# A change to a kernel

A Trainium2 kernel in raw Bass. Each change is traced through the code before it is run; then its result is given, and at the end why.

## The inputs

From the reference program:

~~~python
kernel_name = 'mk_adaln_d1_jaxref_r8_85358e'
_drawn_inputs = setup_inputs
def setup_inputs(seed: int=0):
    np.random.seed(seed)
    _w = jnp.asarray
    def _L0_attn_setup():
        import jax, jax.numpy as jnp
        import numpy as np
        B, T, D = (4, 256, 128)
        key = jax.random.key(seed)
        kx, kq, kk, kv = jax.random.split(key, 4)
        scale = 1.0 / np.sqrt(D)
        return {'x': jax.random.normal(kx, (B, T, D), dtype=jnp.float32), 'Wq': jax.random.normal(kq, (D, D), dtype=jnp.float32) * scale, 'Wk': jax.random.normal(kk, (D, D), dtype=jnp.float32) * scale, 'Wv': jax.random.normal(kv, (D, D), dtype=jnp.float32) * scale}
    _L0_attn_in = _L0_attn_setup()
    def _L0_ffn_setup():
        import jax, jax.numpy as jnp
        import numpy as np
        D = 128
        H = 256
        E = 8
        TOP_K = 2
        N_SHARED = 1
        B, S = (2, 128)
        key = jax.random.key(seed)
        ks = jax.random.split(key, 12)
        sc = 0.02
        return {'hidden': jax.random.normal(ks[0], (B, S, D), jnp.float32), 'router_w': jax.random.normal(ks[1], (D, E), jnp.float32) * sc, 'router_b': jnp.zeros((E,), jnp.float32), 'sw1': jax.random.normal(ks[2], (D, H), jnp.float32) * sc, 'sb1': jnp.zeros((H,), jnp.float32), 'sw2': jax.random.normal(ks[3], (H, D), jnp.float32) * sc, 'sb2': jnp.zeros((D,), jnp.float32), 'rw1': jax.random.normal(ks[4], (E, D, H), jnp.float32) * sc, 'rb1': jnp.zeros((E, H), jnp.float32), 'rw2': jax.random.normal(ks[5], (E, H, D), jnp.float32) * sc, 'rb2': jnp.zeros((E, D), jnp.float32)}
    _L0_ffn_in = _L0_ffn_setup()
    _L0_c = _w((lambda *s: np.random.randn(*s).astype(np.float32) * 0.05)(4, 128))
    _L0_wmod = _w((lambda *s: np.random.randn(*s).astype(np.float32) * 0.05)(128, 6 * 128) * 128 ** (-0.5))
    _d = {'L0_attn_x': _L0_attn_in['x'], 'L0_attn_Wq': _L0_attn_in['Wq'], 'L0_attn_Wk': _L0_attn_in['Wk'], 'L0_attn_Wv': _L0_attn_in['Wv'], 'L0_ffn_router_w': _L0_ffn_in['router_w'], 'L0_ffn_router_b': _L0_ffn_in['router_b'], 'L0_ffn_sw1': _L0_ffn_in['sw1'], 'L0_ffn_sb1': _L0_ffn_in['sb1'], 'L0_ffn_sw2': _L0_ffn_in['sw2'], 'L0_ffn_sb2': _L0_ffn_in['sb2'], 'L0_ffn_rw1': _L0_ffn_in['rw1'], 'L0_ffn_rb1': _L0_ffn_in['rb1'], 'L0_ffn_rw2': _L0_ffn_in['rw2'], 'L0_ffn_rb2': _L0_ffn_in['rb2'], 'L0_c': _L0_c, 'L0_wmod': _L0_wmod}
    _x0 = _d['L0_attn_x']
    _d['L0_attn_x'] = jax.random.normal(jax.random.fold_in(jax.random.key(seed), 1), (4, 512, 128), dtype=_x0.dtype)
    del _x0
    return _d
def setup_inputs(seed=0):
    import zlib
    import numpy as np
    out = dict(_drawn_inputs(seed))
    spreads = {'L0_ffn_router_b': (0.0, 0.8),
     'L0_ffn_sb1': (0.0, 0.8),
     'L0_ffn_sb2': (0.0, 0.287),
     'L0_ffn_rb1': (0.0, 0.8),
     'L0_ffn_rb2': (0.0, 0.8)}
    factors = {'L0_ffn_router_w': 8.0,
     'L0_ffn_sw1': 6.067,
     'L0_ffn_sw2': 5.556,
     'L0_ffn_rw1': 8.0,
     'L0_ffn_rw2': 8.0}
    for name, (base, spread) in spreads.items():
        noise = np.random.default_rng([zlib.crc32(name.encode()), seed]).standard_normal(out[name].shape)
        drawn = base * np.exp(spread * noise) if base else spread * noise
        out[name] = jnp.asarray(drawn.astype(out[name].dtype))
    for name, factor in factors.items():
        out[name] = (out[name] * factor).astype(out[name].dtype)
    return out
~~~

## The kernel

This version passes the check below. Parts that the changes do not touch are left out, as marked.

~~~python
import concourse.bass as bass
from concourse import mybir
from contextlib import ExitStack
import math
F32 = mybir.dt.float32
F32R = mybir.dt.float32r
ALU = mybir.AluOpType
ACT = mybir.ActivationFunctionType
AX = mybir.AxisListType
P = 128
EPS = 1e-5
def adaln_attention_moe(nc, x, early, late, router_b, w1, w2, rb2, out):
    B, S, D = x.shape
    T = S // P
    E = rb2.shape[0]
    NE = E + 1
    HC = w1.shape[2] // P
    NK = NE * HC
    assert D == P and S == 512 and w1.shape[1] == NE
    SCALE = float(D) ** -0.5
    HB = 2
    HT = T // HB
# ... lines 23 to 34 stand in the diff
            return ctx.enter_context(nc.sbuf_tensor(name, shape, dt))
        def sem(name):
            return ctx.enter_context(nc.semaphore(name))
        def full(t):
            return t.bitcast(F32)
        early_sb = sb("early_sb", [P, early.shape[1]])
        late_sb = sb("late_sb", [P, late.shape[1]])
        c_t = early_sb[:, 0:B]
        wmod = early_sb[:, B:B + 6 * D].rearrange("p (m n) -> p m n", m=6)
        o = 0
        wq = late_sb[:, o:o + D]; o += D
        wk = late_sb[:, o:o + D]; o += D
        wv = late_sb[:, o:o + D]; o += D
        router_w = late_sb[:, o:o + E]; o += E
        b1 = late_sb[:, o:o + NK].rearrange("p (e c) -> p e c", c=HC); o += NK
# ... lines 50 to 55 left out
        order = sb("order", [P, E])
# ... lines 57 to 89 left out
        x1_sb = sb("x1_sb", [P, B, T, D])
        stats = sb("stats", [P, 2, B, T, 6])
        mv = sb("mv", [P, 2, B, T, 2])
        ve = sb("ve", [P, 2, B, T])
        rstd = sb("rstd", [P, 2, B, T])
        n_sb = sb("n_sb", [P, B, T, D])
        ht = sb("ht", [P, S])[:]
        ht_hi = sb("ht_hi", [P, 2, S], F32R)
        ht_lo = sb("ht_lo", [P, 2, S], F32R)
        q_hi = sb("q_hi", [P, 2, S], F32R)
        q_lo = sb("q_lo", [P, 2, S], F32R)
        nmax = sb("nmax", [P, B, T])
        rsum = sb("rsum", [P, B, T])
        rinv = sb("rinv", [P, B, T])
        n_mid = sb("n_mid", [P, T, D])
        p_sb = sb("p_sb", [P, T, S])
        pt_sb = sb("pt_sb", [P, HB, T, HT * P])
# ... lines 107 to 124 stand in the diff
        wb_even = sb("wb_even", [P, E, S])
        wb = (wb_even, w_sb[:, 0:E * S].rearrange("p (e s) -> p e s", e=E))
        wt_dram = nc.dram_tensor("wt_dram", [B, E, S], F32).ap()
        h2 = sb("h2", [P, 2, S])
        h2_hi = sb("h2_hi", [P, B, S], F32R)
        h2_lo = sb("h2_lo", [P, B, S], F32R)
        SL = 4
        act_sb = p_sb
        t_sb = pt_sb[:].rearrange("p a k q -> p (a k q)").rearrange("p (a s) -> p a s", a=SL)
        t_hi = sb("t_hi", [P, SL, S], F32R)
        t_lo = sb("t_lo", [P, SL, S], F32R)
        out_sb = x_sb[:, 0:2]
        y_sb = x_sb[:, 2:4].rearrange("p b t d -> p b (t d)")
        bank = [ctx.enter_context(nc.psum_tensor(f"bank{i}", [P, 512], F32)) for i in range(8)]
        s_ps, t_ps = bank[0:2], bank[2:4]
        a_ps, q_ps, c_ps, o_ps = bank[4:8]
# ... lines 141 to 146 stand in the diff
        small_in = sem("small_in")
        w1_in = sem("w1_in")
        w2_in = sem("w2_in")
        stored = [sem(f"stored{i}") for i in range(2)]
        stored_last = sem("stored_last")
        consts_ready = sem("consts_ready")
        silu_exp_ready = sem("silu_exp_ready")
        silu_steps = sem("silu_steps")
        modulation_mm = sem("modulation_mm")
        cols_ready = sem("cols_ready")
        cols1_ready = sem("cols1_ready")
        g_cols_steps = sem("g_cols_steps")
        wv_ga_ready = sem("wv_ga_ready")
        wv_ga_transposed = sem("wv_ga_transposed")
        wvt_ga_ready = sem("wvt_ga_ready")
# ... lines 162 to 196 left out
        var_eps2_ready = sem("var_eps2_ready")
        rstd2_ready = sem("rstd2_ready")
        n2_ready = sem("n2_ready")
        n2_transposed = sem("n2_transposed")
        h2_ready = sem("h2_ready")
        h2_hi_ready = sem("h2_hi_ready")
        h2_lo_ready = sem("h2_lo_ready")
        router_mm = sem("router_mm")
        logits_ready = sem("logits_ready")
        route_steps_done = sem("route_steps_done")
# ... lines 207 to 209 left out
        wst_ready = sem("wst_ready")
        wst_transposed = sem("wst_transposed")
        wt_rows_ready = sem("wt_rows_ready")
        wt_t_ready = sem("wt_t_ready")
# ... lines 214 to 223 left out
        out_ready = sem("out_ready")
        block = ctx.enter_context(nc.Block())
        def q_pieces(b):
            return ((q_ps[:, 0:P], slice(0, P)), (c_ps[:, P:S], slice(P, S))) if b == 0 else ((q_ps[:], slice(0, S)),)
# ... lines 228 to 233 left out
        def _(sp):
# ... lines 235 to 238 left out
            sp.dma_start(late_sb[:], late).then_inc(late_in, 16)
# ... lines 240 to 246 left out
            sp.dma_start(rb_sb[:], router_b.to_broadcast([P, E])).then_inc(small_in, 16)
            def spread_weights(b):
                sp.wait_ge(wt_rows_ready, b + 1)
                sp.dma_start(wt_dram[b], wt_rows[WHOLE:WHOLE + E, b % 2]).then_inc(wt_stored, 16)
# ... lines 251 to 253 left out
                for e in range(1, NE):
# ... lines 255 to 258 left out
                    sp.dma_start(wb[b % 2][:, e - 1], wt_dram[b, e - 1:e].to_broadcast([P, S])).then_inc(wb_in[e], 16)
            def store(b):
                sp.wait_ge(out_ready, b + 1)
                sp.dma_start(out[b].rearrange("(p t) d -> p t d", t=T), out_sb[:, b % 2]).then_inc(stored[b % 2], 16)
            def store_half(h):
                ts = slice(h * HT, (h + 1) * HT)
                sp.wait_ge(out_ready, B + h)
# ... lines 266 to 270 left out
            for h in range(HB):
# ... lines 272 to 274 left out
            sp.wait_ge(stored_last, 16 * HB)
        @block.gpsimd
        def _(pool):
            pool.memset(half[:], -0.5).then_inc(consts_ready, 1)
            pool.memset(ident[:], 0.0).then_inc(consts_ready, 1)
            for e in range(E):
                i = pool.memset(order[:, e:e + 1], float(E - e))
            i.then_inc(consts_ready, 1)
            pool.memset(wst[:], 0.0).then_inc(consts_ready, 1)
# ... lines 284 to 288 left out
            def rsqrt_var(n, b, ves, rss):
                pool.wait_ge(ves, b + 1)
                pool.tensor_tensor(rstd[:, n, b], ve[:, n, b], half[:], ALU.pow).then_inc(rss, 1)
                pool.wait_ge(rss, b + 1)
            def norm1(b):
                rsqrt_var(0, b, var_eps1_ready, rstd1_ready)
# ... lines 295 to 297 left out
            def normalise(n, b, src, readers, read, dst, done):
                pool.tensor_tensor(n_mid[:], src[:, b], mv[:, n, b, :, 0:1].to_broadcast([P, T, D]), ALU.subtract).then_inc(centred, 1)
# ... lines 300 to 302 left out
                pool.tensor_tensor(dst, n_mid[:], rstd[:, n, b, :, None].to_broadcast([P, T, D]), ALU.mult).then_inc(done, 1)
            def norm2(b):
                rsqrt_var(1, b, var_eps2_ready, rstd2_ready)
                normalise(1, b, x1_sb, (n2_transposed,), b, n2_sb[:], n2_ready)
            def add_vrow(b):
                pool.wait_ge(vrow_ready, 1)
                pool.wait_ge(n_ready, b + 1)
                pool.tensor_tensor(x_sb[:, b], x_sb[:, b], vrow[:, b:b + 1].to_broadcast([P, T, D]), ALU.add).then_inc(vrow_added, 1)
            def router_exp(b):
                pool.wait_ge(logits_less_max_ready, b + 1)
                pool.tensor_tensor(ex[:, b], euler[:], le[:, b], ALU.pow).then_inc(router_exp_ready, 1)
            def h2_split_lo(b):
                pool.wait_ge(h2_hi_ready, b + 1)
                pool.tensor_tensor(h2_lo[:, b], h2[:, b % 2], full(h2_hi[:, b]), ALU.subtract).then_inc(h2_lo_ready, 1)
            def weights_lo(e):
                pool.wait_ge(w_hi_ready, e + 1)
                pool.tensor_tensor(w1_lo[:, e], w1_sb[:, e], full(w1_hi[:, e]), ALU.subtract)
                pool.tensor_tensor(w2_lo[:, e], w2_sb[:, e], full(w2_hi[:, e]), ALU.subtract).then_inc(w_lo_ready, 1)
# ... lines 321 to 324 left out
            pool.tensor_tensor(wv_ga[:], wv[:, None].to_broadcast([P, B, D]), ga[:, :, None].to_broadcast([P, B, D]),
                               ALU.mult).then_inc(wv_ga_ready, 1)
            for u in range(U):
                b, first = u // HB, u % HB == 0
                if first and b:
                    add_vrow(b - 1)
                if u == U - 2:
                    h2_split_lo(0)
                    norm2(1)
                if u == U - 1:
                    add_vrow(B - 1)
                if not first and b + 2 < B:
                    norm1(b + 2)
                if u == 1:
                    pool.wait_ge(wvt_ga_ready, 1)
                    pool.wait_ge(cols1_ready, 1)
                    pool.tensor_tensor(wvg[:], wvt_ga[:], ca1[:, :, None].to_broadcast([P, B, D]), ALU.mult).then_inc(wvg_ready, 1)
                if u == U - 3:
                    norm2(0)
                if u >= 3:
# ... lines 345 to 354 stand in the diff
            act.wait_ge(early_in, 16)
            act.activation(silu_e[:], c_t, ACT.Exp, scale=-1.0).then_inc(silu_exp_ready, 1)
            def ht_make(b):
                act.wait_ge(n_transposed, b + 1)
                if b == 0:
                    act.wait_ge(cols1_ready, 1)
                else:
                    act.wait_ge(ht_lo_ready, b)
                    act.wait_ge(ht_hi_ready, b)
                act.activation(ht, a_ps[:], ACT.Identity, scale=ca1[:, b:b + 1], bias=cols[:, SA, b:b + 1]).then_inc(ht_ready, 1)
                act.wait_ge(ht_ready, b + 1)
                if b >= 2:
                    act.wait_ge(scores_ready, T * (b - 1))
                    act.wait_ge(ht_lo_ready, b - 1)
# ... lines 369 to 395 left out
            def h2_make(b):
                act.wait_ge(n2_transposed, b + 1)
                act.wait_ge(cols1_ready, 2)
                if b >= 2:
                    act.wait_ge(h2_lo_ready, b - 1)
                    act.wait_ge(router_mm, b - 1)
                act.activation(h2[:, b % 2], a_ps[:], ACT.Identity, scale=cb1[:, b:b + 1], bias=cols[:, SB, b:b + 1]).then_inc(h2_ready, 1)
                act.wait_ge(h2_ready, b + 1)
                act.activation(h2_hi[:, b], h2[:, b % 2], ACT.Copy).then_inc(h2_hi_ready, 1)
            def weights_hi(e):
                if e == 0:
                    act.wait_ge(w1_in, 16)
                    act.wait_ge(w2_in, 16)
                act.activation(w1_hi[:, e], w1_sb[:, e], ACT.Copy)
                act.activation(w2_hi[:, e], w2_sb[:, e], ACT.Copy).then_inc(w_hi_ready, 1)
            def router_exp(b):
                act.wait_ge(logits_less_max_ready, b + 1)
                act.activation(ex[:, b], le[:, b], ACT.Exp).then_inc(router_exp_ready, 1)
            ht_make(0)
            q_split_hi(0)
            ht_make(1)
            for u in range(U + 1):
                b, first = u // HB, u % HB == 0
                for i in range(HT):
                    if i == 0 and first and 0 < b < B - 1:
# ... lines 421 to 438 stand in the diff
                if u == 1:
                    act.wait_ge(vrow_mm, 1)
                    act.activation(vrow[:], c_ps[:].rearrange("p (b d) -> p b d", b=B), ACT.Copy).then_inc(vrow_ready, 1)
                if 2 <= u < U:
                    for e in range(NE * (u - 2) // (U - 2), NE * (u - 1) // (U - 2)):
                        weights_hi(e)
            def gelus(K):
                b, k = divmod(K, NK)
                act.wait_ge(hidden_ready, K + 1)
                if K >= SL:
                    if (K - SL) % NK < HC:
                        act.wait_ge(t_hi_ready, K - SL + 1)
                        act.wait_ge(t_lo_ready, K - SL + 1)
                    else:
# ... lines 453 to 459 left out
                    act.wait_ge(weighed_ready, weighed(K))
                if K >= SL:
                    act.wait_ge(accumulated, K - SL + 1)
                    act.wait_ge(t_lo_ready, K - SL + 1)
                src = act_sb if k < HC else t_sb
                act.activation(t_hi[:, K % SL], src[:, K % SL], ACT.Copy).then_inc(t_hi_ready, 1)
            def weight_rows(b):
                act.wait_ge(wst_transposed, b + 1)
                if b >= 2:
                    act.wait_ge(wt_stored, 16 * (b - 1))
                act.activation(wt_rows[WHOLE:, b % 2], a_ps[WHOLE:WHOLE + E, :], ACT.Copy).then_inc(wt_rows_ready, 1)
            def y_evac(b, cs=slice(0, S)):
                act.wait_ge(accumulated, (b + 1) * NK)
                if b >= 2:
# ... lines 474 to 481 stand in the diff
            for K in range(B * NK):
                b, k = divmod(K, NK)
                if 2 <= K + 1 < B * NK:
                    gelus(K + 1)
                for late, when in H2_LATE:
                    if K == when + 2:
                        h2_make(late)
                split_hi(K)
                if b + 1 < B and k == WT_AT[b > 0] + 2:
                    weight_rows(b + 1)
                if b and k == 2:
                    y_evac(b - 1)
            for h in range(HB):
                y_evac(B - 1, slice(h * HT * P, (h + 1) * HT * P))
        @block.vector
        def _(dve):
# ... lines 498 to 501 left out
            def layer_mean_var(n, b, sts, mvs, ves):
                dve.wait_ge(sts, (b + 1) * (1 if n == 0 else HB))
                for t in range(T):
                    i = dve.bn_aggr(mv[:, n, b, t], stats[:, n, b, t])
                i.then_inc(mvs, 1)
                dve.wait_ge(mvs, b + 1)
                dve.tensor_scalar(ve[:, n, b], mv[:, n, b, :, 1], EPS, None, ALU.add).then_inc(ves, 1)
# ... lines 509 to 512 left out
            def norm1(b, t0, t1):
                dve.wait_ge(rstd1_ready, b + 1)
                for t in range(t0, t1):
                    i = dve.tensor_scalar(n_sb[:, b, t], x_sb[:, b, t], mv[:, 0, b, t, 0:1], rstd[:, 0, b, t:t + 1],
                                          ALU.subtract, ALU.mult)
                if t1 == T:
                    i.then_inc(n_ready, 1)
            def ht_split_lo(b):
# ... lines 521 to 523 left out
                dve.tensor_tensor(ht_lo[:, b % 2], ht, full(ht_hi[:, b % 2]), ALU.subtract).then_inc(ht_lo_ready, 1)
            def q_split_lo(b, n=0):
# ... lines 526 to 529 left out
                dve.tensor_tensor(q_lo[:, b % 2, cs], ps, full(q_hi[:, b % 2, cs]), ALU.subtract).then_inc(q_lo_ready, 1)
            def row_max(n):
                dve.wait_ge(scores_ready, n + 1)
                dve.tensor_reduce(nmax[:, n // T, n % T:n % T + 1], s_ps[n % 2][:], AX.X, ALU.max, negate=True).then_inc(row_max_ready, 1)
            def row_sums(u):
                b, t0 = u // HB, HT * (u % HB)
                dve.wait_ge(probs_ready, HT * (u + 1))
                dve.reciprocal(rinv[:, b, t0:t0 + HT], rsum[:, b, t0:t0 + HT]).then_inc(rinv_ready, 1)
            def residual(u):
                b, t0 = u // HB, HT * (u % HB)
                dve.wait_ge(rinv_ready, u + 1)
                dve.wait_ge(attention_ready, u + 1)
                dve.wait_ge(vrow_added, b + 1)
                for t in range(t0, t0 + HT):
                    i = dve.scalar_tensor_tensor(x1_sb[:, b, t], o_ps[:, (t - t0) * D:(t - t0 + 1) * D], rinv[:, b, t:t + 1],
                                                 x_sb[:, b, t], ALU.mult, ALU.add)
                i.then_inc(x1_ready, 1)
            def stats2(u):
                b, t0 = u // HB, HT * (u % HB)
                dve.wait_ge(x1_ready, u + 1)
# ... lines 550 to 555 stand in the diff
                    dve.wait_ge(small_in, 64)
                dve.tensor_tensor(lg[:, b], q_ps[:, b * T * E:(b + 1) * T * E].rearrange("p (t e) -> p t e", t=T),
                                  rb_sb[:, None, :].to_broadcast([P, T, E]), ALU.add).then_inc(logits_ready, 1)
                dve.wait_ge(logits_ready, b + 1)
                dve.tensor_reduce(lmax[:, b], lg[:, b], AX.X, ALU.max).then_inc(logit_max_ready, 1)
                dve.wait_ge(logit_max_ready, b + 1)
                dve.tensor_tensor(le[:, b], lg[:, b], lmax[:, b, :, None].to_broadcast([P, T, E]), ALU.subtract).then_inc(logits_less_max_ready, 1)
            def router_steps(b):
                count = [ROUTE_STEPS * b]
                def step(make, *args):
                    if count[0]:
                        dve.wait_ge(route_steps_done, count[0])
                    make(*args).then_inc(route_steps_done, 1)
                    count[0] += 1
# ... lines 570 to 607 stand in the diff
                if b >= 2:
                    dve.wait_ge(accumulated, (b - 1) * NK)
                dve.tensor_copy(wt_t[:, b % 2], a_ps[0:KW, :]).then_inc(wt_t_ready, 1)
            stats1(0)
            dve.wait_ge(silu_exp_ready, 1)
            dve.tensor_scalar(silu_d[:], silu_e[:], 1.0, None, ALU.add).then_inc(silu_steps, 1)
            dve.wait_ge(silu_steps, 1)
            dve.reciprocal(silu_r[:], silu_d[:]).then_inc(silu_steps, 1)
            dve.wait_ge(silu_steps, 2)
            dve.tensor_tensor(silu_s[:], silu_r[:], c_t, ALU.mult).then_inc(silu_steps, 1)
            norm1(0, 0, T)
            dve.wait_ge(modulation_mm, 1)
            dve.tensor_copy(cols[:, SA:CA + 1], t_ps[0][:, 0:2 * B].rearrange("p (m b) -> p m b", m=2)).then_inc(cols_ready, 1)
            dve.wait_ge(cols_ready, 1)
            dve.tensor_scalar(ca1[:], cols[:, CA], 1.0, None, ALU.add).then_inc(cols1_ready, 1)
            stats1(1)
            dve.wait_ge(g_ready, 1)
            dve.tensor_scalar(g_f[:], q_ps[:, 0:D], SCALE, None, ALU.mult).then_inc(g_split_steps, 1)
# ... lines 626 to 628 left out
            dve.tensor_tensor(g_lo[:], g_f[:], full(g_hi[:]), ALU.subtract).then_inc(g_split_steps, 1)
# ... lines 630 to 634 left out
            dve.tensor_scalar(g_sign[:], cols[:, GA:GB + 1], 0.0, 2.0, ALU.is_ge, ALU.mult).then_inc(g_cols_steps, 1)
            dve.tensor_scalar(cb1[:], cols[:, CB], 1.0, None, ALU.add).then_inc(cols1_ready, 1)
            norm1(1, 1, 2)
            dve.wait_ge(g_cols_steps, 1)
            dve.tensor_scalar(g_unit[:], g_sign[:], -1.0, None, ALU.add).then_inc(g_cols_steps, 1)
            norm1(1, 2, 3)
            dve.wait_ge(g_cols_steps, 2)
            dve.tensor_tensor(g_abs[:], g_unit[:], cols[:, GA:GB + 1], ALU.mult).then_inc(g_cols_steps, 1)
            norm1(1, 3, T)
            dve.wait_ge(g_cols_steps, 3)
            dve.scalar_tensor_tensor(g_cols[:], g_abs[:], 0.25, g_unit[:], ALU.max, ALU.mult).then_inc(g_cols_steps, 1)
# ... lines 646 to 649 left out
            dve.tensor_copy(sa_c[:], cols[:, SA, :, None].to_broadcast([P, B, P])).then_inc(sa_c_ready, 1)
            dve.wait_ge(g_cols_steps, 4)
            dve.tensor_scalar(gbb2[:], gb, sb2, None, ALU.mult).then_inc(g_cols_steps, 1)
            layer_mean_var(0, 2, stats1_ready, mean_var1_ready, var_eps1_ready)
            def set_up(u):
                if u == 0:
                    ht_split_lo(1)
                if u == 3:
# ... lines 658 to 660 left out
                    dve.tensor_copy(rb2_st[0:64], full(rb2_hi[0:64]))
                    dve.tensor_tensor(rb2_st[64:KW], rb2_sb[64:KW], full(rb2_hi[64:KW]), ALU.subtract).then_inc(rb2_steps, 1)
            route = router_steps(0)
            def route_on(n):
                for _ in range(n):
                    next(route)
            for u in range(U + 1):
                b, first = u // HB, u % HB == 0
                if u < U:
                    row_max(HT * u)
                    if u == U - 2:
                        router_logits(0)
                    if u == U - 1:
                        route_on(ROUTE_ATTENTION[1])
                    if u >= 3:
                        row_sums(u - 3)
                    row_max(HT * u + 1)
                else:
                    row_sums(u - 3)
                if u:
                    if not first and b + 1 < B:
# ... lines 682 to 689 stand in the diff
                if not first and b + 3 < B:
                    stats1(b + 3)
                if u < U:
                    set_up(u)
                if u == U - 2:
# ... lines 695 to 700 stand in the diff
            stats2(U - 2)
            def weigh(K):
                b, k = divmod(K, NK)
                if k < HC:
                    return
                e = k // HC
                dve.wait_ge(gelu_ready, K + 1)
                dve.wait_ge(wb_in[e], 16 * (b + 1))
                if K >= SL:
                    dve.wait_ge(t_hi_ready, K - SL + 1)
                    dve.wait_ge(t_lo_ready, K - SL + 1)
                elif K == HC:
                    dve.wait_ge(context_ready, U)
                dve.tensor_tensor(t_sb[:, K % SL], act_sb[:, K % SL], wb[b % 2][:, e - 1], ALU.mult).then_inc(weighed_ready, 1)
            def split_lo(K):
# ... lines 716 to 720 left out
                dve.tensor_tensor(t_lo[:, K % SL], src[:, K % SL], full(t_hi[:, K % SL]), ALU.subtract).then_inc(t_lo_ready, 1)
            def output(b):
# ... lines 723 to 725 left out
                dve.tensor_tensor(out_sb[:, b % 2].rearrange("p t d -> p (t d)"), a_ps[:],
                                  x1_sb[:, b].rearrange("p t d -> p (t d)"), ALU.add).then_inc(out_ready, 1)
            def output_half(h):
                ts = slice(h * HT, (h + 1) * HT)
                dve.wait_ge(y_transposed, B + h)
                if h == 0 and B > 2:
                    dve.wait_ge(stored[(B - 1) % 2], 16 * ((B - 1) // 2))
                dve.tensor_tensor(out_sb[:, (B - 1) % 2, ts], y_last_ps[h][:, 0:HT * P].rearrange("p (t d) -> p t d", t=HT),
                                  x1_sb[:, B - 1, ts], ALU.add).then_inc(out_ready, 1)
            weights_t(0)
            split_lo(0)
            residual(U - 1)
            stats2(U - 1)
            for K in range(B * NK):
                b, k = divmod(K, NK)
# ... lines 741 to 760 stand in the diff
                output_half(h)
        @block.tensor
        def _(pe):
            def product(ps, lhs, rhs, start=True, stop=True):
                pe.matmul(ps, lhs[0], rhs[0], start=start, stop=False)
                pe.matmul(ps, lhs[0], rhs[1], start=False, stop=False)
                return pe.matmul(ps, lhs[1], rhs[0], start=False, stop=stop)
            def n_transposes(b):
                pe.wait_ge(n_ready, b + 1)
                if b == 0:
                    pe.wait_ge(consts_ready, 7)
                else:
                    pe.wait_ge(ht_ready, b)
                for t in range(T):
                    i = pe.transpose(a_ps[:, t * P:(t + 1) * P], n_sb[:, b, t], ident[:])
# ... lines 776 to 803 left out
            def context(u):
                b = u // HB
                pe.wait_ge(n_ready, b + 1)
                pe.wait_ge(pt_ready, HT * (u + 1))
                if u:
                    pe.wait_ge(ct_ready, u)
                else:
                    pe.wait_ge(vrow_ready, 1)
                for k in range(T):
                    i = pe.matmul(c_ps[:, 0:HT * P], n_sb[:, b, k], pt_sb[:, u % 2, k], start=(k == 0), stop=(k == T - 1))
                i.then_inc(context_ready, 1)
            def project_out(u):
                b = u // HB
                pe.wait_ge(ct_ready, u + 1)
                if u == 0:
                    pe.wait_ge(wvg_ready, 1)
                else:
                    pe.wait_ge(x1_ready, u)
                for t in range(HT):
                    i = pe.matmul(o_ps[:, t * D:(t + 1) * D], ct[:, t * P:(t + 1) * P], wvg[:, b], start=True, stop=True)
                i.then_inc(attention_ready, 1)
            def n2_transposes(b):
                pe.wait_ge(n2_ready, b + 1)
                pe.wait_ge(ht_ready, B)
                if b:
                    pe.wait_ge(h2_ready, b)
                if b >= 2:
                    pe.wait_ge(wt_t_ready, 1)
                for t in range(T):
                    i = pe.transpose(a_ps[:, t * P:(t + 1) * P], n2_sb[:, t], ident[:])
                i.then_inc(n2_transposed, 1)
            def router(b):
                pe.wait_ge(h2_ready, b + 1)
                if b == 0:
                    pe.wait_ge(q_lo_ready, B + 1)
                for t in range(T):
                    i = pe.matmul(q_ps[:, (b * T + t) * E:(b * T + t + 1) * E], h2[:, b % 2, t * P:(t + 1) * P], router_w, start=True, stop=True)
                i.then_inc(router_mm, 1)
            def w_transposes(b):
                pe.wait_ge(wst_ready, b + 1)
                pe.wait_ge(h2_ready, B - 2 if b == 0 else B)
                if b:
                    pe.wait_ge(wt_t_ready, b)
                if b >= 2:
                    pe.wait_ge(out_ready, b - 1)
                for t in range(T):
                    i = pe.transpose(a_ps[0:WHOLE + E, t * P:(t + 1) * P], wst[:, t], ident[:])
                i.then_inc(wst_transposed, 1)
            def modulation(ps, parts):
                for n, m in enumerate(parts):
                    i = pe.matmul(ps[:, n * B:(n + 1) * B], wmod[:, IN_WMOD[m]], silu_s[:], start=True, stop=True)
                i.then_inc(modulation_mm, 1)
            pe.wait_ge(silu_steps, 3)
            modulation(t_ps[0], (SA, CA))
            n_transposes(0)
            pe.wait_ge(late_in, 16)
            pe.matmul(q_ps[:, 0:D], wq, wk, start=True, stop=True).then_inc(g_ready, 1)
            modulation(t_ps[1], (SB, CB, GA, GB))
            q_project(0)
            n_transposes(1)
            for u in range(U + 1):
                b, first = u // HB, u % HB == 0
                for i in range(HT):
                    if i == 0 and first and 0 < b < B - 1:
                        n_transposes(b + 1)
                    if u < U:
                        scores(HT * u + i)
                    if u:
                        p_transposes(HT * (u - 1) + i)
                    if i == 0 and not first and b + 1 < B:
# ... lines 874 to 881 stand in the diff
                        i = pe.transpose(o_ps[:, n * D:(n + 1) * D], wv_ga[:, n], ident[:])
                    i.then_inc(wv_ga_transposed, 1)
                if u == 1:
                    pe.wait_ge(wvt_ga_ready, 1)
                    pe.wait_ge(sa_c_ready, 1)
                    for n in range(B):
                        i = pe.matmul(c_ps[:, n * D:(n + 1) * D], sa_c[:, n], wvt_ga[:, n], start=True, stop=True)
# ... lines 889 to 898 stand in the diff
                if k == 0:
                    pe.wait_ge(h2_hi_ready, b + 1)
                    pe.wait_ge(h2_lo_ready, b + 1)
                if b == 0 and c == 0:
                    pe.wait_ge(w_lo_ready, e + 1)
                if K < 2:
                    pe.wait_ge(probs_ready, T * B - 1 + K)
                elif K < AHEAD:
                    pe.wait_ge(pt_ready, T * B - 3 + K)
                else:
                    pe.wait_ge(gelu_ready, K - AHEAD + 1)
                cs = slice(c * P, (c + 1) * P)
                product(hid_ps[K % AHEAD][:], (w1_hi[:, e, cs], w1_lo[:, e, cs]), (h2_hi[:, b], h2_lo[:, b])).then_inc(hidden_ready, 1)
            def accumulate(K):
                b, k = divmod(K, NK)
                e, c = divmod(k, HC)
                if K == 0:
                    pe.wait_ge(ct_ready, U)
                if k == 0 and b == 1:
                    pe.wait_ge(x1_ready, U)
# ... lines 919 to 926 left out
            def expert_bias(b):
                pe.wait_ge(wt_t_ready, b + 1)
# ... lines 929 to 931 left out
            def y_transposes(b):
                pe.wait_ge(y_ready, b + 1)
                pe.wait_ge(wt_t_ready, min(b + 2, B))
                if b:
                    pe.wait_ge(out_ready, b)
                for t in range(T):
                    i = pe.transpose(a_ps[:, t * P:(t + 1) * P], y_sb[:, b % 2, t * P:(t + 1) * P], ident[:])
                i.then_inc(y_transposed, 1)
            def y_transposes_half(h):
                pe.wait_ge(y_ready, B + h)
                pe.wait_ge(out_ready, B - 1)
                pe.wait_ge(logits_ready, B)
                for t in range(HT):
                    n = h * HT + t
# ... lines 946 to 951 stand in the diff
            context(U - 1)
            hidden(2)
            hidden(3)
            project_out(U - 1)
            for K in range(B * NK):
                b, k = divmod(K, NK)
                n = K + AHEAD
                if n < B * NK:
                    hidden(n)
                if b + 1 < B and k == WT_AT[b > 0]:
                    w_transposes(b + 1)
                for late, when in H2_LATE:
                    if K == when:
                        n2_transposes(late)
                for late, when in LOGITS_LATE:
                    if K == when:
                        router(late)
# ... lines 969 to 973 left out
            for h in range(HB):
                y_transposes_half(h)
def kernel(L0_attn_x, L0_attn_Wq, L0_attn_Wk, L0_attn_Wv, L0_ffn_router_w, L0_ffn_router_b, L0_ffn_sw1, L0_ffn_sb1,
# ... lines 977 to 981 left out
    E, D, H = f(L0_ffn_rw1).shape
# ... lines 983 to 987 left out
    late = np.concatenate([f(L0_attn_Wq), f(L0_attn_Wk), f(L0_attn_Wv), f(L0_ffn_router_w),
                           b1.reshape(P, -1), f(L0_ffn_sb2)[:, None]], axis=1)
    arrays = {
        "x": f(L0_attn_x), "early": early, "late": late, "router_b": f(L0_ffn_router_b)[None],
# ... lines 992 to 995 left out
    args = [nc.dram_tensor(n, a.shape, mybir.dt.from_np(a.dtype), kind="ExternalInput").ap() for n, a in arrays.items()]
# ... lines 997 to 1000 left out
~~~

## The check

Each version is built for the chip and then run in the instruction-level simulator with its race detector on. The run must end, and the outputs must be finite and agree with the reference within bounds. A version can fail by a data race, a semaphore race, a deadlock, NaN or inf, wrong values, a read of memory that it has not written, or a refusal by the build. The simulator fills memory that was never written with NaN and refuses most reads of bytes that still belong to an earlier tile.

## Change 1, to the kernel above

~~~diff
--- before.py
+++ after.py
@@ -23,12 +23,14 @@
     U = B * HB
     KW = 64 + E
     WHOLE = 96
-    H2_LATE = ((B - 2, 1), (B - 1, 5))
-    LOGITS_LATE = ((B - 2, 4), (B - 1, 8))
+    H2_LATE = ((B - 2, 1), (B - 1, 29))
+    LOGITS_LATE = ((B - 2, 4), (B - 1, 33))
+    NORM2_LAST = 24
+    H2_LO_LATE = ((B - 2, 19), (B - 1, 35))
     AHEAD = 4
     ROUTE_STEPS = 18
     ROUTE_ATTENTION = (7, 6)
-    ROUTE_AT = (3, 0)
+    ROUTE_PASSAGE = 6
     WT_AT = (12, 12)
     with ExitStack() as ctx:
         def sb(name, shape, dt=F32):
@@ -107,18 +109,12 @@
         ct = sb("ct", [P, HT * P])
         n2_sb = sb("n2_sb", [P, T, D])
         lg = sb("lg", [P, B, T, E])
-        lmax = sb("lmax", [P, B, T])
         le = sb("le", [P, B, T, E])
         ex = sb("ex", [P, B, T, E])
-        es = sb("es", [P, T])
-        er = sb("er", [P, T])
-        pr = sb("pr", [P, T, E])
-        pr_left = sb("pr_left", [P, T, E])
-        top = sb("top", [P, T])
-        is_top = sb("is_top", [P, T, E])
-        first_of = sb("first_of", [P, T])
-        chosen = sb("chosen", [P, 2, T, E])
-        wt = sb("wt", [P, T, E])
+        es = sb("es", [P, T])[:]
+        top = sb("top", [P, T])[:]
+        first_of = sb("first_of", [P, T])[:]
+        chosen_first = sb("chosen_first", [P, T, E])[:]
         wst = sb("wst", [P, T, WHOLE + E])
         wt_t = sb("wt_t", [KW, 2, S], F32R)
         wt_rows = sb("wt_rows", [WHOLE + E, 2, S])
@@ -141,6 +137,17 @@
         hid_ps = bank[0:AHEAD]
         acc_ps = bank[6:8]
         y_last_ps = (a_ps, q_ps)
+        def in_q_bank(n, width, count):
+            o = (B + n) * T * E
+            t = q_ps[:, o:o + count * width]
+            return t.rearrange("p (n w) -> p n w", n=count)
+        pr = in_q_bank(0, E, T)
+        pr_left = in_q_bank(1, E, T)
+        is_top = in_q_bank(2, E, T)
+        chosen = (chosen_first, in_q_bank(3, E, T))
+        wt = in_q_bank(4, E, T)
+        er = in_q_bank(5, T, 1)[:, 0]
+        lmax = in_q_bank(6, T, B)
         early_in = sem("early_in")
         x_in = [sem(f"x_in{b}") for b in range(B)]
         late_in = sem("late_in")
@@ -345,10 +352,9 @@
                     for e in range(NE * (u - 3) // (U - 3), NE * (u - 2) // (U - 3)):
                         weights_lo(e)
             h2_split_lo(1)
-            norm2(B - 2)
-            norm2(B - 1)
             for b in range(2, B):
-                h2_split_lo(b)
+                rsqrt_var(1, b, var_eps2_ready, rstd2_ready)
+            for b in range(2, B):
                 router_exp(b)
         @block.scalar
         def _(act):
@@ -421,18 +427,16 @@
                         ht_make(b + 1)
                     if u:
                         pt_evict(HT * (u - 1) + i)
-                    if i == 1 and u == U - 1:
-                        h2_make(1)
                     if i == 0 and not first and b + 1 < B:
                         q_split_hi(b + 1)
                     if u < U:
                         exps(HT * u + i)
                     if i == 0 and u == U - 2:
                         router_exp(0)
-                if u == U - 3:
-                    h2_make(0)
                 if u >= 2:
                     c_evict(u - 2)
+                if u in (U - 3, U - 1):
+                    h2_make((u - U + 3) // HB)
                 if u == 0:
                     act.wait_ge(wv_ga_transposed, 1)
                     act.activation(wvt_ga[:], o_ps[:].rearrange("p (b d) -> p b d", b=B), ACT.Copy).then_inc(wvt_ga_ready, 1)
@@ -474,8 +478,8 @@
                     act.wait_ge(y_transposed, b - 1)
                 act.activation(y_sb[:, b % 2, cs], acc_ps[b % 2][:, cs], ACT.Identity, scale=gb[:, b:b + 1],
                                bias=gbb2[:, b:b + 1]).then_inc(y_ready, 1)
+            weight_rows(0)
             router_exp(1)
-            weight_rows(0)
             gelus(0)
             gelus(1)
             c_evict(U - 1)
@@ -550,6 +554,16 @@
                 layer_stats(1, b, x1_sb, stats2_ready, t0, t0 + HT)
                 if u % HB == HB - 1:
                     layer_mean_var(1, b, stats2_ready, mean_var2_ready, var_eps2_ready)
+            def norm2(b, t):
+                if t == 0:
+                    dve.wait_ge(rstd2_ready, b + 1)
+                    dve.wait_ge(n2_transposed, b)
+                i = dve.tensor_scalar(n2_sb[:, t], x1_sb[:, b, t], mv[:, 1, b, t, 0:1], rstd[:, 1, b, t:t + 1], ALU.subtract, ALU.mult)
+                if t == T - 1:
+                    i.then_inc(n2_ready, 1)
+            def h2_split_lo(b):
+                dve.wait_ge(h2_hi_ready, b + 1)
+                dve.tensor_tensor(h2_lo[:, b], h2[:, b % 2], full(h2_hi[:, b]), ALU.subtract).then_inc(h2_lo_ready, 1)
             def router_logits(b):
                 dve.wait_ge(router_mm, b + 1)
                 if b == 0:
@@ -570,38 +584,38 @@
                 def by_token(a):
                     return a[:, :, None].to_broadcast([P, T, E])
                 dve.wait_ge(router_exp_ready, b + 1)
-                step(dve.tensor_reduce, es[:], ex[:, b], AX.X, ALU.add)
+                step(dve.tensor_reduce, es, ex[:, b], AX.X, ALU.add)
                 yield
-                step(dve.reciprocal, er[:], es[:])
+                step(dve.reciprocal, er, es)
                 yield
-                step(dve.tensor_tensor, pr[:], ex[:, b], by_token(er), ALU.mult)
+                step(dve.tensor_tensor, pr, ex[:, b], by_token(er), ALU.mult)
                 yield
                 for n, left in enumerate((pr, pr_left)):
-                    step(dve.tensor_reduce, top[:], left[:], AX.X, ALU.max)
+                    step(dve.tensor_reduce, top, left, AX.X, ALU.max)
                     yield
-                    step(dve.tensor_tensor, is_top[:], left[:], by_token(top), ALU.is_ge)
+                    step(dve.tensor_tensor, is_top, left, by_token(top), ALU.is_ge)
                     yield
-                    step(dve.tensor_tensor, is_top[:], is_top[:], order[:, None].to_broadcast([P, T, E]), ALU.mult)
+                    step(dve.tensor_tensor, is_top, is_top, order[:, None].to_broadcast([P, T, E]), ALU.mult)
                     yield
-                    step(dve.tensor_reduce, first_of[:], is_top[:], AX.X, ALU.max)
+                    step(dve.tensor_reduce, first_of, is_top, AX.X, ALU.max)
                     yield
-                    step(dve.tensor_tensor, chosen[:, n], is_top[:], by_token(first_of), ALU.is_equal)
+                    step(dve.tensor_tensor, chosen[n], is_top, by_token(first_of), ALU.is_equal)
                     yield
                     if n == 0:
-                        step(dve.scalar_tensor_tensor, pr_left[:], chosen[:, 0], -2.0, pr[:], ALU.mult, ALU.add)
+                        step(dve.scalar_tensor_tensor, pr_left, chosen[0], -2.0, pr, ALU.mult, ALU.add)
                         yield
-                step(dve.tensor_tensor, chosen[:, 0], chosen[:, 0], chosen[:, 1], ALU.add)
+                step(dve.tensor_tensor, chosen[0], chosen[0], chosen[1], ALU.add)
                 yield
-                step(dve.tensor_tensor, wt[:], chosen[:, 0], pr[:], ALU.mult)
+                step(dve.tensor_tensor, wt, chosen[0], pr, ALU.mult)
                 yield
                 if b:
                     dve.wait_ge(wst_transposed, b)
-                step(dve.tensor_copy, wst[:, :, 0:E].bitcast(F32R), wt[:])
+                step(dve.tensor_copy, wst[:, :, 0:E].bitcast(F32R), wt)
                 yield
-                dve.tensor_copy(wst[:, :, 64:64 + E].bitcast(F32R), wt[:])
-                step(dve.tensor_copy, wst[:, :, WHOLE:WHOLE + E], wt[:])
+                dve.tensor_copy(wst[:, :, 64:64 + E].bitcast(F32R), wt)
+                step(dve.tensor_copy, wst[:, :, WHOLE:WHOLE + E], wt)
                 assert count[0] == ROUTE_STEPS * (b + 1)
-                dve.tensor_tensor(wst[:, :, 32:32 + E].bitcast(F32R), wt[:], wst[:, :, 0:E], ALU.subtract).then_inc(wst_ready, 1)
+                dve.tensor_tensor(wst[:, :, 32:32 + E].bitcast(F32R), wt, wst[:, :, 0:E], ALU.subtract).then_inc(wst_ready, 1)
                 yield
             def weights_t(b):
                 dve.wait_ge(wt_rows_ready, b + 1)
@@ -682,8 +696,6 @@
                         q_split_lo(b + 1)
                     if first and b < B - 1:
                         ht_split_lo(b + 1)
-                if u == U:
-                    router_logits(1)
                 if u >= 3:
                     residual(u - 3)
                     stats2(u - 3)
@@ -695,6 +707,11 @@
                     route_on(ROUTE_ATTENTION[0])
                 if u == U - 1:
                     route_on(ROUTE_STEPS - sum(ROUTE_ATTENTION))
+            router_logits(1)
+            route = router_steps(1)
+            route_on(ROUTE_PASSAGE)
+            for t in range(T):
+                norm2(2, t)
             row_sums(U - 2)
             row_sums(U - 1)
             residual(U - 2)
@@ -741,20 +758,24 @@
                 if K + 1 < B * NK:
                     weigh(K + 1)
                 if b + 1 < B:
-                    if k == ROUTE_AT[b > 0]:
+                    if b and k == 0:
                         route = router_steps(b + 1)
-                    if k >= ROUTE_AT[b > 0]:
-                        next(route, None)
+                    next(route, None)
                 if K:
                     split_lo(K)
                 for late, when in LOGITS_LATE:
                     if K == when + 1:
                         router_logits(late)
                 if b + 1 < B:
-                    if k >= ROUTE_AT[b > 0] and (b == 0 or k < 5):
+                    if b and k < 5:
                         next(route, None)
                     if k == WT_AT[b > 0] + 3:
                         weights_t(b + 1)
+                if NORM2_LAST <= K < NORM2_LAST + T:
+                    norm2(B - 1, K - NORM2_LAST)
+                for late, when in H2_LO_LATE:
+                    if K == when:
+                        h2_split_lo(late)
                 if b and k == 6:
                     output(b - 1)
             for h in range(HB):
@@ -874,8 +895,6 @@
                         q_project(b + 1)
                     if i == 0 and u == U - 2:
                         router(0)
-                if u == U:
-                    router(1)
                 if u == 0:
                     pe.wait_ge(wv_ga_ready, 1)
                     for n in range(B):
@@ -889,10 +908,10 @@
                     i.then_inc(vrow_mm, 1)
                 if u >= 3:
                     project_out(u - 3)
+                if u >= 2:
+                    context(u - 2)
                 if u in (U - 3, U - 1):
                     n2_transposes((u - U + 3) // HB)
-                if u >= 2:
-                    context(u - 2)
             def hidden(K):
                 b, k = divmod(K, NK)
                 e, c = divmod(k, HC)
@@ -946,6 +965,7 @@
                     i = pe.transpose(y_last_ps[h][:, t * P:(t + 1) * P], y_sb[:, (B - 1) % 2, n * P:(n + 1) * P], ident[:])
                 i.then_inc(y_transposed, 1)
             w_transposes(0)
+            router(1)
             hidden(0)
             hidden(1)
             project_out(U - 2)
~~~

### Trace

Step 1. The diff in order. B=4, T=4, HB=2, U=8, E=8, NE=9, HC=2, so NK=18 and B*NK=72.
- Constants: `H2_LATE` becomes ((2,1),(3,29)) and `LOGITS_LATE` ((2,4),(3,33)). `NORM2_LAST=24` and `H2_LO_LATE=((2,19),(3,35))` are new. `ROUTE_AT` goes, `ROUTE_PASSAGE=6` comes.
- SBUF: routing scratch leaves SBUF; es, top, first_of and chosen_first stay.
- PSUM: `in_q_bank` puts pr, pr_left, is_top, chosen[1], wt, er and lmax into bank 5 (q_ps).
- GpSimd: norm2(2), norm2(3), h2_split_lo(2) and h2_split_lo(3) removed; of these only norm2's `rsqrt_var` stays for b=2,3.
- ScalarE: h2_make(0)/(1) move after `c_evict`; `weight_rows(0)` goes before `router_exp(1)`.
- VectorE: new norm2 and h2_split_lo; router_logits(1) and six route steps follow the attention loop; new placements in the K loop.
- TensorE: router(1) moves after w_transposes(0); context goes before n2_transposes.

Step 2. Bank 5 layout. The offset is o=(4+n)*32. pr is 128:160, pr_left 160:192, is_top 192:224, chosen[1] 224:256, wt 256:288. er takes 288:292 (count 1, width 4, then `[:, 0]` gives [P,4]). lmax has n=10, count 4, width 4: 320:336 (B=T=4). All lie below 512 and are disjoint from the logits in 0:128. All are fp32, so the rule on 4-byte PSUM writes holds.

Step 3. Does any VectorE instruction take two tensor inputs from PSUM? The Trainium skill's PSUM page says the second would read as zeros.
- `pr`: ex (SBUF) and er (PSUM).
- `is_top`: left (PSUM) and top (SBUF); then is_top with order (SBUF); then is_top with first_of (SBUF).
- `pr_left`: chosen[0] (SBUF) and pr (PSUM).
- `chosen[0]+chosen[1]`: SBUF and PSUM. `wt`: chosen[0] (SBUF) and pr.
- the wst low part: wt (PSUM) and wst (SBUF). `le`: lg (SBUF) and lmax (PSUM).
Each has at most one PSUM tensor, which explains why chosen_first stays in SBUF. No GpSimd operand is in the bank: router_exp reads le, which is SBUF.

Step 4. Route step counts. The generator yields 3+6+5+1+1+1+1=18 times. For b=0: 7+6+5=18. For b=1: 6 before the K loop, then one per trip at K=0..11, finishing with `wst_ready` at K=11, in time for w_transposes(1) at K=12. For b=2: two per trip at K=18..22, one at K=23..30. Those counts agree.

Step 5. The passage between the loops. PE runs w_transposes(0) (wst_ready 1, h2_ready 2), then router(1) (h2_ready 2). VectorE completes route 0 at u=7, so wst_ready 1 comes first, and router(1) cannot meet route 0's bank 5 accesses. router_logits(1) waits `router_mm` 2. ScalarE runs weight_rows(0), then router_exp(1) once logits_less_max_ready is 2. GpSimd's h2_split_lo(1) needs h2_hi_ready 2, from h2_make(1) at u=7. rsqrt_var(1,2) needs var_eps2_ready 3, from stats2(5), issued at u=8 in the loop. norm2(2,t) waits rstd2_ready 3 and n2_transposed 2. No cycle appears here.

Step 6. Can the two producers of `h2_lo_ready` swap? GpSimd gives 1 and 2, VectorE 3 and 4. VectorE's first increment at K=19 follows norm2(2), which waited for rstd2_ready 3, issued on GpSimd's FIFO behind h2_split_lo(1). No swap is visible.

Step 7. Is router(2) ordered with VectorE's scratch in bank 5? PE at K=4 waits `h2_ready` 3, then writes q_ps[:, 64:96]. VectorE at K=4 issues route step 11, `step(dve.tensor_tensor, is_top, left, by_token(top), ALU.is_ge)`, which reads pr_left and writes is_top in bank 5; step 12 follows at K=5, before router_logits(2) waits `router_mm` 3. ScalarE's h2_make(2) at K=3 waits n2_transposed 3, h2_lo_ready 1 and router_mm 1, none of which covers step 11. VectorE's `weigh(5)` waits gelu_ready 6, not router_mm. Neither side waits on the other. The columns differ, but the PSUM page says disjoint columns of one bank × quadrant still collide. This is a possible bank conflict, dependent on timing.

Step 8. h2_make(3): where do its counts come from, and who needs them? `h2_ready` gains one per h2_make: b=0 at u=5, b=1 at u=7, b=2 at ScalarE K=1+2=3, b=3 at ScalarE K=29+2=31. It first waits `n2_transposed` 4. That increment comes from n2_transposes(3), which PE issues at K=29 and which itself waits `n2_ready` 4, from norm2(3,3) at VectorE K=27.

Step 9. Who waits for h2_ready 4? `pe.wait_ge(h2_ready, B - 2 if b == 0 else B)` in w_transposes, which the diff leaves alone. PE calls it under `if b + 1 < B and k == WT_AT[b > 0]: w_transposes(b + 1)`. With WT_AT=(12,12), the first call is K=12 with argument 1. There b is not 0, so the wait is h2_ready >= 4.
Before the change, H2_LATE had (3,5): n2_transposes(3) went out at PE K=5 and h2_make(3) at ScalarE K=7, both ahead of K=12. Now PE's stream at K=12 has issued n2_transposes 0, 1 and 2 only, so n2_transposed is 3 and h2_ready can reach 3 at most.

Step 10. Can another engine break that? ScalarE's h2_make(3) is at K=31 and needs PE's K=29. PE stands at K=12 in its own in-order stream. ScalarE soon stalls as well: hidden(16) was issued at PE K=12, before the wait, but hidden(17) at K=13 is not, so gelus(17) never gets hidden_ready 18. VectorE then stalls on gelu_ready 18. At K=15 weights_t(1) stops it on wt_rows_ready, which needs wst_transposed 2, behind the same PE wait. norm2(3) at K=24 is never reached. No increment of h2_ready exists elsewhere in the printed lines. The cycle closes on every schedule.

Step 11. Remaining places, briefly. n2_transposes(3) at K=29 would follow output(0) at VectorE K=24 through n2_ready 4 (K=27), so its a_ps write is ordered. router(3) at K=33 would follow route 2 through wst_ready 3 in w_transposes(2). Neither is reached.

Step 12. Weighing. The PE wait at K=12 for h2_ready 4 depends on PE's own K=29 and is certain. The bank 5 overlap at K=4 comes earlier in the stream, but depends on router(2) and two small vector steps meeting, or on a detector that counts disjoint columns of one bank. The certain fault ranks first: a hang is forecast, with a data race as the alternative.

Verdict before the run: it deadlocks (chance of passing: 2 in 100).

### Result

The version failed with a data race.

~~~text
PsumBankConflict: PSUM bank conflict (core 0): PE WRITE(bank5) and the earlier DVE WRITE(bank5) both use PSUM bank 5, partitions 0-31, and nothing orders them: the earlier instruction is DVE instruction #198 and engine PE is only synchronized with DVE instructions through #196.
Prior Instruction I-1370 : DVE TensorTensor wait:S[route_steps_done]>=28 out=[dt.float32@bank5_set+192:[[512, 128], [1, 32]]] in=[dt.float32@bank5_set+160:[[512, 128], [1, 32]], dt.float32@top_set:[[4, 128], [1, 4], [0, 8]]] op=AluOpType.is_ge  update:S[route_steps_done]++1
Current Instruction I-2449 :  PE Matmult wait:S[h2_ready]>=3 out=[dt.float32@bank5_set+64:[[512, 128], [1, 8]]] in=[dt.float32@late_sb_set+384:[[411, 128], [1, 8]], dt.float32@h2_set:[[1024, 128], [1, 128]]] start_tensor_calc=True stop_tensor_calc=True tile_size=(128, 128) tile_position=(0, 0) 
~~~

## Trying a fix

Step 7 found it: I-1370 is VectorE's `is_top` write behind `route_steps_done` 28, I-2449 is router(2)'s matmul behind `h2_ready` 3, both in bank 5. Router(2) must follow route 1 through w_transposes(1). Steps 8 to 10's separate circular wait needs mending too.

~~~diff
--- before.py
+++ after.py
@@ -25,5 +25,5 @@
     WHOLE = 96
     H2_LATE = ((B - 2, 1), (B - 1, 29))
-    LOGITS_LATE = ((B - 2, 4), (B - 1, 33))
+    LOGITS_LATE = ((B - 2, 12), (B - 1, 33))
     NORM2_LAST = 24
     H2_LO_LATE = ((B - 2, 19), (B - 1, 35))
@@ -863,5 +863,5 @@
             def w_transposes(b):
                 pe.wait_ge(wst_ready, b + 1)
-                pe.wait_ge(h2_ready, B - 2 if b == 0 else B)
+                pe.wait_ge(h2_ready, min(B - 2 + b, B))
                 if b:
                     pe.wait_ge(wt_t_ready, b)
~~~

At K=12 TensorE waits `wst_ready` 2 in w_transposes(1), then issues router(2); VectorE takes its logits at K=13, before route 2 starts at K=18. The counts 2, 3, 4, 4 of `h2_ready` match the last reader of `a_ps` and end the hang. At K=30 the wait for ScalarE's K=31 needs only hidden(32), already issued. The left-out placement of y_transposes remains the main risk. Chance of passing: 88 in 100.

The patched version passed the check.

The run confirms both edits together, not each alone; the patched version was not run on a chip. It cures the pair and gives up overlap of `router(2)` with route 1. Corrections: "must follow route 1 through w_transposes(1)" is too strong, since a direct `wst_ready` 2 wait in front of router(2) at its new place would serve. At the old place, K=4, that wait would hang: VectorE's K=11, which gives `wst_ready` 2, first needs `gelu_ready` 13 in `weigh(12)`, and so `hidden(12)`, which TensorE issues at K=8. "needs only hidden(32)" omits `n2_transposed` 4 from K=29. "2, 3, 4, 4" fails for `w_transposes(3)`, whose last `a_ps` reader is `output(1)`, covered by `out_ready` 2.

## Why change 1 failed

Two engines in one PSUM bank × quadrant need an order even at disjoint columns; the PSUM page gives this rule. Before the change the route scratch lay in SBUF, so route steps needed no order against router matmuls. A chip is harmed whenever the two overlap: the page reports `PSUM_COLLISION` and dropped writes, its measurement for TensorE and VectorE writes at disjoint columns coming from one host.

The trace in hindsight. Step 12 went wrong. Step 7 had the exact pair but called it "dependent on timing", and step 12 for that reason put the hang at K=12 first. The check objects to a missing order; it claims no overlap in time. A missing wait in the printed code was therefore enough, and K=4 comes before K=12 in both streams.

The hang of step 9 stands by the code, though no run showed it: `w_transposes(1)` needs `h2_ready` 4 while `n2_transposes(3)` is at K=29. The patched version removes it with `min(B - 2 + b, B)`, which gives 3.

Step 10 misplaced the stalls. ScalarE would stop no later than K=14, in `weight_rows(1)` on `wst_transposed` 2, before `gelus(17)`. VectorE would then stop no later than K=15 at `weigh(16)`, on `gelu_ready` 17, before `weights_t(1)`. Step 2 gives `lmax` n=10; the call passes n=6, and 10 is B + n, so its range 320:336 is right.

The original kernel also ran `router(2)` at K=4, so the matmul's place was no fault until the scratch moved.

To carry over. When scratch moves into a PSUM bank that TensorE still writes, require an order, by one wait or a chain of waits, between each matmul there and each VectorE or ScalarE access to the same bank × quadrant, disjoint columns included. Rank an unordered pair that comes earlier in the streams above a later certain hang.
